# A change to a kernel

A Trainium2 kernel in raw Bass. Each change is traced through the code before it is run; then its result is given, and at the end why.

## The inputs

From the reference program:

~~~python
kernel_name = 'mk_gnn_preln_d2_gnn_r8_5cfd81'
~~~

The reference program's inputs, by name, type and shape:

~~~text
x: float32 [6250, 128]
src: int32 [206250]
dst: int32 [206250]
edge_attr_128: float32 [206250, 128]
edge_weight: float32 [206250]
L0_gnn_kernel: float32 [128, 128]
L0_gnn_bias: float32 [128]
L1_gnn_W_fwd: float32 [256, 128]
L1_gnn_b_fwd: float32 [128]
L1_gnn_W_back: float32 [256, 128]
L1_gnn_b_back: float32 [128]
L1_gnn_gamma: float32 [128]
L1_gnn_beta: float32 [128]
~~~

## The kernel

This version passes the check below. Parts that the changes do not touch are left out, as marked.

~~~python
from contextlib import ExitStack
import numpy as np
import concourse.bass as bass
from concourse import mybir
F32 = mybir.dt.float32
BF16 = mybir.dt.bfloat16
I32 = mybir.dt.int32
ALU = mybir.AluOpType
ACT = mybir.ActivationFunctionType
AX_X = mybir.AxisListType.X
N = 6250
E = 206250
F = 128
P = 128
NP, NT = 125, 50
J = 8
GE = P * J
NG = 2 * -(-E // (2 * GE))
EP = NG * GE
FULL = E // GE
TAILP, TAILJ = divmod(E - FULL * GE, J)
PADKEY = N
SPARE = N + 1
ROWS = 6400
REC = 4
K = 8
LN_EPS = 1e-5
# ... lines 28 to 30 left out
SLOTS = 64
STEP = 4
NEAR = E // STEP + 1
TILES = ROWS // P
HI = -(-N // P)
SUPER = TILES // 2
PAIRS = P
HH = 2 * HI
ROUND = 12582912.0
def semaphores(nc, ctx, prefix):
    taken = []
    def sem(name):
        taken.append(nc.alloc_semaphore(prefix + name))
        return taken[-1]
    def clear():
        nc.clear_and_free_semaphores(taken)
        nc.all_engine_barrier()
    ctx.callback(clear)
    return sem
class Net:
    pass
def setup_and_degrees(nc, d):
    with ExitStack() as ctx:
        sb = lambda name, shape, dt=F32: ctx.enter_context(nc.sbuf_tensor(name, shape, dt))
        sem = semaphores(nc, ctx, "setup_")
# ... lines 56 to 75 left out
        stat = sb("stat", [NP, 3, NT])
        src_f, dst_f, rel_f, w = (rec[:, :, r, :] for r in range(REC))
        hist, hist_dst, spread = d.bank[0:3]
        edges_in = sem("edges_in")
        x_in = sem("x_in")
        zeroed = sem("zeroed")
# ... lines 82 to 84 left out
        done = sem("done")
# ... lines 86 to 90 left out
        var_ready = sem("var_ready")
        std_ready = sem("std_ready")
# ... lines 93 to 95 left out
        sums_ready, mean_ready, scale_ready, normed = sem("sums_ready"), sem("mean_ready"), sem("scale_ready"), sem("normed")
        hot_used = sem("hot_used")
        step = sem("step")
        stored = sem("stored")
        cleared = sem("cleared")
        block = ctx.enter_context(nc.Block())
        @block.sync
        def _(sp):
            sp.dma_start(x[:], d.x.rearrange("(p t) f -> p t f", p=NP)).then_inc(x_in, 16)
            sp.wait_ge(pads, 3)
            for a, t in ((d.src, src_i[:]), (d.dst, dst_i[:]), (d.w, w)):
                sp.dma_start(t[:, 0:FULL, :], a[0:FULL * GE].rearrange("(g p j) -> p g j", p=P, j=J)).then_inc(edges_in, 16)
                at = FULL * GE
                sp.dma_start(t[0:TAILP, FULL, :], a[at:at + TAILP * J].rearrange("(p j) -> p j", j=J)).then_inc(edges_in, 16)
                sp.dma_start(t[TAILP:TAILP + 1, FULL, 0:TAILJ], a[at + TAILP * J:E].rearrange("(p j) -> p j", p=1)).then_inc(edges_in, 16)
            sp.wait_ge(rec_ready, 1)
            linear = lambda a: a.rearrange("(g p j) -> p g j", p=P, j=J)
            for a, t in ((d.src_i, src_i[:]), (d.dst_i, dst_i[:]), (d.src_f, src_f), (d.dst_f, dst_f), (d.rel_f, rel_f)):
                sp.dma_start(linear(a), t).then_inc(stored, 16)
            sp.dma_start(d.rec.rearrange("g p r -> p g r"), rec[:].rearrange("p g r j -> p g (r j)")).then_inc(stored, 16)
            sp.wait_ge(stored, 16 * 6)
            sp.dma_start(d.near, bass.AP(d.src_f.tensor, 0, [[STEP, NEAR], [1, SLOTS]])).then_inc(stored, 16)
            sp.wait_ge(zeroed, 1)
# ... lines 119 to 123 left out
            for t in (d.g, d.h1):
                sp.dma_start(t[N:ROWS, :].rearrange("(p r) f -> p (r f)", r=2), zeros[0:(ROWS - N) // 2, 0:2 * F]).then_inc(cleared, 16)
            sp.wait_ge(g_ready, 1)
            sp.dma_start(d.g[0:N, :].rearrange("(p t) f -> p t f", p=NP), xc[:]).then_inc(stored, 16)
            sp.wait_ge(stored, 16 * 8)
            sp.wait_ge(cleared, 16 * (5 * len(d.cleared) + 2))
        @block.gpsimd
        def _(pool):
            nc.gpsimd.memset(d.ident[:], 0.0).then_inc(ident_ready, 1)
            nc.gpsimd.memset(d.ones[:], 1.0).then_inc(iota_ready, 1)
            nc.gpsimd.iota(iota_i[:], pattern=[[1, P]], base=0, channel_multiplier=0).then_inc(iota_ready, 1)
            nc.gpsimd.iota(d.part_i[:], pattern=[[0, J]], base=0, channel_multiplier=1).then_inc(iota_ready, 1)
            pool.wait_ge(ident_ready, 1)
            nc.gpsimd.affine_select(out=d.ident[:], in_=d.ident[:], compare_op=ALU.not_equal, fill=1.0, base=0,
                                    pattern=[[-1, P]], channel_multiplier=1).then_inc(ident_ready, 1)
            pool.wait_ge(ident_ready, 2)
            nc.gpsimd.memset(d.attr_sums[:], 0.0).then_inc(ident_ready, 1)
            nc.gpsimd.memset(zeros[:], 0.0).then_inc(zeroed, 1)
        @block.scalar
        def _(act):
            act.wait_ge(x_in, 16)
            for t in range(NT):
                nc.scalar.activation(xc[:, t, :], x[:, t, :], ACT.Copy, accum_out=stat[:, 0, t:t + 1]).then_inc(sums_ready, 1)
            act.wait_ge(mean_ready, 1)
            for t in range(NT):
                nc.scalar.activation(xc[:, t, :], x[:, t, :], ACT.Square, bias=stat[:, 0, t:t + 1], accum_out=stat[:, 1, t:t + 1]).then_inc(sums_ready, 1)
            act.wait_ge(var_ready, 1)
            nc.scalar.activation(stat[:, 2, :], stat[:, 1, :], ACT.Sqrt).then_inc(std_ready, 1)
            act.wait_ge(scale_ready, 1)
            for t in range(NT):
                nc.scalar.activation(xc[:, t, :], x[:, t, :], ACT.Relu, bias=stat[:, 0, t:t + 1], scale=stat[:, 1, t:t + 1]).then_inc(normed, 1)
            act.wait_ge(var_ready, 2)
            nc.scalar.activation(stat[:, 2, :], deg[:], ACT.Sqrt).then_inc(std_ready, 1)
        @block.vector
        def _(dve):
            count = [0]
            def link(ins):
                count[0] += 1
                ins.then_inc(done, 1)
                dve.wait_ge(done, count[0])
# ... lines 164 to 170 stand in the diff
            link(nc.vector.tensor_copy(d.part[:], d.part_i[:]))
            nc.vector.tensor_tensor(d.before_me[:], d.iota[:], d.part[:, 0:1].to_broadcast([P, P]), ALU.is_lt)
            link(nc.vector.tensor_scalar(d.spare[:], d.part[:], float(SPARE), None, ALU.add))
            dve.wait_ge(edges_in, 16 * 9)
            nc.vector.tensor_copy(src_f, src_i[:])
            nc.vector.tensor_copy(dst_f, dst_i[:]).then_inc(dst_ready, 1)
            dve.wait_ge(dst_ready, 1)
            for m, node in enumerate((src_f, dst_f)):
                link(nc.vector.tensor_scalar(row_f[:], node, 1.0 / NT, 0.5 / NT - 0.5, ALU.mult, ALU.add))
                link(nc.vector.tensor_scalar(row_f[:], row_f[:], ROUND, ROUND, ALU.add, ALU.subtract))
                nc.vector.tensor_copy(row_of[:, m, :, :], row_f[:])
                link(nc.vector.scalar_tensor_tensor(col_of[:, m, :, :], row_f[:], -float(NT), node, ALU.mult, ALU.add))
            link(nc.vector.tensor_copy(w_parts[:, 0, :, :], w))
            link(nc.vector.tensor_tensor(row_f[:], w, w_parts[:, 0, :, :], ALU.subtract))
            link(nc.vector.tensor_copy(w_parts[:, 1, :, :], row_f[:]))
            link(nc.vector.tensor_tensor(w_parts[:, 2, :, :], row_f[:], w_parts[:, 1, :, :], ALU.subtract))
            link(nc.vector.tensor_copy(numbers[:], d.iota[:].unsqueeze(2).to_broadcast([P, P, WJ])))
# ... lines 188 to 190 left out
            nc.vector.tensor_tensor(rel_f, dst_f, base_b[:].unsqueeze(2).to_broadcast([P, NG, J]), ALU.subtract).then_inc(rec_ready, 1)
# ... lines 192 to 198 left out
            nc.vector.tensor_scalar(stat[:, 0, :], stat[:, 0, :], -1.0 / F, None, ALU.mult).then_inc(mean_ready, 1)
            dve.wait_ge(sums_ready, 2 * NT)
            nc.vector.tensor_scalar(stat[:, 1, :], stat[:, 1, :], 1.0 / F, LN_EPS, ALU.mult, ALU.add).then_inc(var_ready, 1)
            dve.wait_ge(std_ready, 1)
            link(nc.vector.reciprocal(stat[:, 1, :], stat[:, 2, :]))
            nc.vector.tensor_tensor(stat[:, 0, :], stat[:, 0, :], stat[:, 1, :], ALU.mult).then_inc(scale_ready, 1)
            dve.wait_ge(wide_summed, 1)
            nc.vector.tensor_scalar(d.windowed[:], spread[0:1, 256:257], 0.5, None, ALU.is_lt)
            def one_hots(i, h):
# ... lines 208 to 215 left out
                for part in range(3):
                    last = nc.vector.tensor_tensor(col_w[:, h, part, :, :], col_w[:, h, 3, :, :],
                                                   pair(w_parts[:, part, :, :]).to_broadcast([P, NT, WJ]), ALU.mult)
                last.then_inc(hot_ready, 1)
# ... lines 220 to 241 left out
        def _(pe):
# ... lines 243 to 260 left out
def edge_pass(nc, d, name, rows_from, row_at, key_row, tables, weighted=False, attr=False, window_sums=False):
    width = tables[0].shape[1]
    windowed = row_at is None
    key_lin = (d.src_f, d.dst_f)[key_row]
    with ExitStack() as ctx:
        sb = lambda nm, shape, dt=F32: ctx.enter_context(nc.sbuf_tensor(f"{name}_{nm}", shape, dt))
        sem = semaphores(nc, ctx, name + "_")
# ... lines 268 to 270 left out
        earlier = sb("earlier", [P, J, P])
        before = sb("before", [P, J])
# ... lines 273 to 286 left out
        B = 4
        bank, row_bank, win_bank = d.bank[0:B], d.bank[4:6], d.bank[6:8]
# ... lines 289 to 298 left out
        row_ready = sem("row_ready")
# ... lines 300 to 308 left out
        block = ctx.enter_context(nc.Block())
# ... lines 310 to 320 left out
        def _(sp):
            def half(i, h, first):
# ... lines 323 to 394 left out
        def _(dve):
            def add_window(g, h):
# ... lines 397 to 400 left out
                at = bass.ds(base, P)
                nc.vector.tensor_tensor(d.attr_sums[:, at], d.attr_sums[:, at], win_bank[h][:, 0:P], ALU.add).then_inc(window_added, 1)
            def half(i, h, first):
# ... lines 404 to 440 left out
        def _(pe):
            def half(i, h, first):
# ... lines 443 to 463 left out
                for j in range(J):
# ... lines 465 to 470 left out
                    last = nc.tensor.matmul(bank[j % B][:, 0:F], same[:, h, j, :], pay[:, h, j, :], start=True, stop=True)
                    if attr:
                        last = nc.tensor.matmul(bank[j % B][:, F:2 * F], same[:, h, j, :], attrs[:, h, j, :], start=True, stop=True)
                    last.then_inc(summed, 1)
# ... lines 475 to 479 left out
        def _(act):
            def half(i, h, first):
                g = 2 * i + h
                def make_pay(j):
# ... lines 484 to 489 left out
                    if windowed:
                        act.wait_ge(row_ready, J * g + j + 1)
                        row = row_bank[j % 2][:, 0:F]
                    else:
                        act.wait_ge(rows_in[h][j], 16 * (i + 1))
                        row = rows[:, h, j, :]
                    if weighted:
                        nc.scalar.activation(pay[:, h, j, :], row, ACT.Copy, scale=rec[:, h, 3, j:j + 1]).then_inc(paid, 1)
                    else:
                        nc.scalar.copy(pay[:, h, j, :], row).then_inc(paid, 1)
                make_pay(0)
                for j in range(J):
                    make_pay(j + 1)
                    act.wait_ge(summed, J * g + j + 1)
                    if not first:
                        act.wait_ge(added[j % K], 16 * (per_table * (g - 2) + j // K + 1))
                    nc.scalar.copy(sums[:, h, j, :], bank[j % B][:, 0:width]).then_inc(staged, 1)
            loop(act, half)
def gcn_nodes(nc, d):
# ... lines 509 to 620 stand in the diff
        tile_cnt_b = sb("tile_cnt_b", [TILES, P])
        after_me = sb("after_me", [P, P])
# ... lines 623 to 655 stand in the diff
            pool.sem_inc(turns, 1)
            for t in range(TILES):
                nc.gpsimd.indirect_dma_start(
                    out=near[:, t, :], out_offset=None, in_=d.near,
                    in_offset=bass.IndirectOffsetOnAxis(ap=near_row_i[:, t:t + 1], axis=0)).then_inc(near_in, 16)
        @block.vector
        def _(dve):
            count = [0]
            def link(ins):
# ... lines 665 to 732 stand in the diff
        sem = semaphores(nc, ctx, "ds_")
        QN = WJ
        GOES = PAIRS // QN
        PB = 4
        BATCHES = PAIRS // PB
        PER_GO = QN // PB
        HB = 4
        BLOCKS = -(-HI // HB)
        src_sums = sb("src_sums", [F, TILES * P])
        parts = sb("parts", [P, TILES, 3, F], BF16)
        now = sb("now", [P, 2, 2, 3, F], BF16)
        counts = sb("counts", [P, 2, HI, 2, P], BF16)
        turned = sb("turned", [P, 2, 2, HB * P], BF16)
        lo_hot = sb("lo_hot", [P, 2, P, QN], BF16)
        hi_hot = sb("hi_hot", [P, 2, HH, QN], BF16)
# ... lines 748 to 750 left out
        pair_bank, row_bank, back_bank = d.bank[0:2], d.bank[2:4], d.bank[6:8]
        turn_bank = [b[:].bitcast(BF16) for b in d.bank[4:6]]
        h1_in, ready, done, parts_ready, src_zeroed = sem("h1_in"), sem("ready"), sem("done"), sem("parts_ready"), sem("src_zeroed")
# ... lines 754 to 756 left out
        turn_ready, turn_copied = sem("turn_ready"), sem("turn_copied")
        back_ready, src_added = sem("back_ready"), sem("src_added")
        row_ready, row_copied = sem("row_ready"), sem("row_copied")
        row_stored = [sem(f"row_stored{h}") for h in range(2)]
        now_ready, src_stored, store_turns = sem("now_ready"), sem("src_stored"), sem("store_turns")
        block = ctx.enter_context(nc.Block())
# ... lines 763 to 765 left out
        def loop(eng, pair_of_tiles, peeled=0):
            pair_of_tiles(0, 0, True, False)
            pair_of_tiles(0, 1, True, False)
            last = SUPER // 2 - peeled
# ... lines 770 to 777 left out
        def _(sp):
            sp.dma_start(src_sums[:].rearrange("p (t f) -> p t f", f=F), d.h1.rearrange("(t p) f -> p t f", p=P)).then_inc(h1_in, 16)
            def store(i, h, first, last):
                t = 2 * i + h
                sp.wait_ge(row_copied, t + 1)
                sp.sem_inc(store_turns, 1)
                sp.dma_start(d.row_t[:, bass.ds(t * 2 * P, 2 * P)], row_stage[:, h, :]).then_inc(row_stored[h], 16)
            loop(sp, store)
            sp.wait_ge(src_added, SUPER * BLOCKS)
            sp.dma_start(d.src_t[:, 0:N], src_sums[:, 0:N]).then_inc(src_stored, 16)
            sp.wait_ge(src_stored, 16)
            for h in range(2):
                sp.wait_ge(row_stored[h], 16 * ((SUPER + 1 - h) // 2))
        @block.gpsimd
        def _(pool):
            pool.wait_ge(parts_ready, 1)
            def take(i, h, first, last):
                t = 2 * i + h
                if not first:
                    pool.wait_ge(counts_used, t - 1)
                nc.gpsimd.tensor_copy(now[:, h, :, :, :], parts[:, bass.ds(2 * t, 2), :, :]).then_inc(now_ready, 1)
            loop(pool, take)
        @block.vector
        def _(dve):
            count = [0]
            def link(ins):
                count[0] += 1
                ins.then_inc(done, 1)
                dve.wait_ge(done, count[0])
# ... lines 807 to 816 left out
            h1 = src_sums[:].rearrange("p (t f) -> p t f", f=F)
# ... lines 818 to 827 left out
            def add(i, h, first, last):
                t = 2 * i + h
                for b in range(BLOCKS):
# ... lines 831 to 836 left out
                    here = src_sums[:, b * HB * P:b * HB * P + n]
# ... lines 838 to 843 left out
        def _(pe):
            def pairs(t, h, batch, first=False):
                go, at = divmod(batch, PER_GO)
# ... lines 847 to 850 left out
                for c in range(PB):
                    q = at * PB + c
                    last = nc.tensor.matmul(pair_bank[batch % 2][:, c * HH:(c + 1) * HH], lo_hot[:, go % 2, :, q], hi_hot[:, go % 2, :, q],
# ... lines 854 to 862 left out
            def products(i, h, first, last):
# ... lines 864 to 867 left out
                def turn(b):
                    if b >= BLOCKS:
                        return
                    u, v = BLOCKS * t + b, (BLOCKS * h + b) % 2
                    if not (first and h == 0 and b < 2):
                        pe.wait_ge(turn_copied, u - 1)
                    for half in range(2):
                        for k in range(wide(b)):
                            at = (half * HB + k) * P
                            ins = nc.tensor.transpose(turn_bank[v][:, at:at + P], counts[:, h, b * HB + k, half, :], ident_b[:])
                    ins.then_inc(turn_ready, 1)
                turn(0)
                for b in range(BLOCKS):
                    turn(b + 1)
                    for k in range(wide(b)):
                        tile = b * HB + k
                        for s in range(3):
                            ins = nc.tensor.matmul(row_bank[h][:, 0:2 * P], parts[:, tile, s, :],
# ... lines 886 to 939 left out
def turn_tables(nc, d, name, tables, outs):
    with ExitStack() as ctx:
        sb = lambda nm, shape, dt=F32: ctx.enter_context(nc.sbuf_tensor(f"{name}_{nm}", shape, dt))
        sem = semaphores(nc, ctx, name + "_")
        M = len(outs)
        part = sb("part", [P, K, M * F])
        total = sb("total", [P, M * F])
        stage = sb("stage", [P, M, P])
        loaded, added, turned, folded, stored = sem("loaded"), sem("added"), sem("turned"), sem("folded"), sem("stored")
        store_turns = sem("store_turns")
        turn = d.bank[0:M]
        block = ctx.enter_context(nc.Block())
        @block.sync
        def _(sp):
            def block_of_rows(b):
                at = bass.ds(b * P, P)
                for k in range(K):
                    sp.dma_start(part[:, k, :], tables[k][at, 0:M * F]).then_inc(loaded, 16)
                sp.wait_ge(folded, M * (b + 1))
                sp.sem_inc(store_turns, 1)
                for m, out in enumerate(outs):
                    sp.dma_start(out[:, at], stage[:, m, :]).then_inc(stored, 16)
            block_of_rows(0)
            with sp.Fori(1, ROWS // P) as b:
                block_of_rows(b)
            sp.wait_ge(stored, 16 * M * (ROWS // P))
        @block.vector
        def _(dve):
            with dve.Fori(0, ROWS // P) as b:
                dve.wait_ge(loaded, 16 * K * (b + 1))
                nc.vector.reduce_sum(total[:], part[:].rearrange("p k f -> p f k"), AX_X).then_inc(added, 1)
        @block.tensor
        def _(pe):
            with pe.Fori(0, ROWS // P) as b:
                pe.wait_ge(added, b + 1)
                for m in range(M):
                    last = nc.tensor.transpose(turn[m][:, 0:P], total[:, m * F:(m + 1) * F], d.ident[:])
                last.then_inc(turned, 1)
        @block.scalar
        def _(act):
            def keep(b, first):
                act.wait_ge(turned, b + 1)
                if not first:
                    act.wait_ge(stored, 16 * M * b)
                for m in range(M):
                    nc.scalar.copy(stage[:, m, :], turn[m][:, 0:P]).then_inc(folded, 1)
            keep(0, True)
            with act.Fori(1, ROWS // P) as b:
                keep(b, False)
def relational_sums(nc, d):
    with ExitStack() as ctx:
        sb = lambda nm, shape, dt=F32: ctx.enter_context(nc.sbuf_tensor("n2a_" + nm, shape, dt))
        sem = semaphores(nc, ctx, "n2a_")
        HT = NT // 2
        acc = sb("acc", [NP, 2, HT, F])
        part = sb("part", [NP, 2, HT, F])
# ... lines 996 to 999 left out
        bias = sb("bias", [NP, 2, F])
        scratch = sb("scratch", [NP, 2, F])
        turned, prod = d.bank[0:2], d.bank[2:4]
        w_in, sums_in = sem("w_in"), sem("sums_in")
        acc_in = sem("acc_in")
        part_in = [sem(f"part_in{b}") for b in range(2)]
        part_used = sem("part_used")
        turn_ready, turn_copied = sem("turn_ready"), sem("turn_copied")
        prod_ready, prod_used = sem("prod_ready"), sem("prod_used")
        agg_ready, stored = sem("agg_ready"), sem("stored")
        block = ctx.enter_context(nc.Block())
# ... lines 1011 to 1035 left out
        def _(dve):
# ... lines 1037 to 1044 left out
            for r in range(2):
                if r:
                    dve.wait_ge(stored, 16 * r)
                for tt in range(HT):
# ... lines 1049 to 1053 left out
                    last = nc.vector.scalar_tensor_tensor(agg[:, tt, :], bias[:, 1, :], d.cnt_dst[:, t:t + 1], scratch[:, t % 2, :], ALU.mult, ALU.add)
# ... lines 1055 to 1058 left out
        def _(pe):
            pe.wait_ge(w_in, 16 * 6)
            pe.wait_ge(sums_in, 16 * 3)
            def turn(t):
                r, tt = divmod(t, HT)
                if t >= NT:
                    return
                if tt == 0:
                    pe.wait_ge(part_used, (K - 1) * (r + 1))
                if t >= 2:
                    pe.wait_ge(turn_copied, t - 1)
                nc.tensor.transpose(turned[t % 2][:, 0:NP], acc[:, r, tt, :], d.ident[0:NP, 0:NP]).then_inc(turn_ready, 1)
# ... lines 1071 to 1081 left out
        def _(act):
            for t in range(NT):
                act.wait_ge(turn_ready, t + 1)
                if t >= 2:
                    act.wait_ge(prod_ready, t - 1)
                nc.scalar.copy(turn_sb[:, t % 2, :], turned[t % 2][:, 0:NP]).then_inc(turn_copied, 1)
def last_nodes(nc, d):
    with ExitStack() as ctx:
        sb = lambda name, shape, dt=F32: ctx.enter_context(nc.sbuf_tensor("n2_" + name, shape, dt))
        sem = semaphores(nc, ctx, "n2_")
        agg = sb("agg", [NP, NT, F])
        h1 = sb("h1", [NP, NT, F])
        x1 = sb("x1", [NP, NT, F])
# ... lines 1095 to 1097 left out
        stat = sb("stat", [NP, 3, NT])
        agg_in, loaded, done = sem("agg_in"), sem("loaded"), sem("done")
        var_ready, std_ready = sem("var_ready"), sem("std_ready")
        out_ready, stored = sem("out_ready"), sem("stored")
        block = ctx.enter_context(nc.Block())
        nodes = lambda t: t[0:N, :].rearrange("(p t) f -> p t f", p=NP)
        @block.sync
        def _(sp):
            sp.dma_start(agg[:], nodes(d.agg)).then_inc(agg_in, 16)
            sp.dma_start(h1[:], nodes(d.h1)).then_inc(loaded, 16)
            sp.dma_start(x1[:], nodes(d.x1)).then_inc(loaded, 16)
            for a, t in ((d.gamma, gamma), (d.beta, beta)):
                sp.dma_start(t[:], a.rearrange("(o f) -> o f", o=1).to_broadcast([NP, F])).then_inc(loaded, 16)
            sp.wait_ge(out_ready, 1)
            sp.dma_start(nodes(d.out), work[:]).then_inc(stored, 16)
            sp.wait_ge(stored, 16)
        @block.scalar
        def _(act):
            act.wait_ge(var_ready, 1)
            nc.scalar.activation(stat[:, 2, :], stat[:, 1, :], ACT.Sqrt).then_inc(std_ready, 1)
        @block.vector
        def _(dve):
            count = [0]
            def link(ins):
                count[0] += 1
                ins.then_inc(done, 1)
                dve.wait_ge(done, count[0])
            per_node = lambda r: stat[:, r, :].unsqueeze(2).to_broadcast([NP, NT, F])
# ... lines 1126 to 1138 left out
            nc.vector.tensor_scalar(stat[:, 1, :], stat[:, 1, :], 1.0 / F, LN_EPS, ALU.mult, ALU.add).then_inc(var_ready, 1)
            dve.wait_ge(std_ready, 1)
# ... lines 1141 to 1144 left out
            nc.vector.tensor_tensor(work[:], agg[:], x1[:], ALU.add).then_inc(out_ready, 1)
def program(nc, d):
    dram = lambda name, shape, dt=F32: nc.dram_tensor(name, shape, dt).ap()
    d.src_i, d.dst_i = dram("src_pad", (EP,), I32), dram("dst_pad", (EP,), I32)
    d.src_f, d.dst_f, d.rel_f = dram("src_key", (EP,)), dram("dst_key", (EP,)), dram("dst_offset", (EP,))
    d.rec = dram("edge_records", (NG, P, REC * J))
    d.g, d.h1, d.x1 = dram("g", (ROWS, F)), dram("h1", (ROWS, F)), dram("x1", (ROWS, F))
    d.agg, d.count_dst = dram("agg", (ROWS, F)), dram("count_dst", (N,))
    d.near = dram("near", (NEAR, SLOTS))
    d.attr_t, d.row_t, d.src_t = dram("attr_sums_t", (F, ROWS)), dram("row_sums_t", (F, ROWS)), dram("src_sums_t", (F, ROWS))
    d.tab_gcn = [dram(f"gcn_sums{k}", (ROWS, 2 * F)) for k in range(K)]
    d.tab_rows = [dram(f"row_sums{k}", (ROWS, F)) for k in range(K)]
    d.tab_dst = [dram(f"dst_sums{k}", (ROWS, 2 * F)) for k in range(K)]
    d.cleared = d.tab_gcn + d.tab_rows + d.tab_dst
    with ExitStack() as ctx:
        sb = lambda name, shape, dt=F32: ctx.enter_context(nc.sbuf_tensor(name, shape, dt))
        d.dinv = sb("dinv", [NP, NT])
        d.cnt = sb("cnt", [NP, NT])
        d.cnt_src, d.cnt_dst = sb("cnt_src", [NP, NT]), sb("cnt_dst", [NP, NT])
        d.ident = sb("ident", [P, P])
        d.ones = sb("ones", [P, P])
        d.iota = sb("iota", [P, P])
        d.part_i = sb("part_i", [P, J], I32)
        d.part = sb("part", [P, J])
        d.before_me = sb("before_me", [P, P])
        d.spare = sb("spare", [P, J])
        d.base_i = sb("base_i", [1, NG], I32)
        d.windowed = sb("windowed", [1, 1], I32)
        d.dense = sb("dense", [1, 1], I32)
        d.lo = sb("lo", [P, SUPER, PAIRS], BF16)
        d.hi = sb("hi", [P, SUPER, PAIRS], BF16)
        d.bank = [ctx.enter_context(nc.psum_tensor(f"bank{b}", [P, 512], F32)) for b in range(8)]
        with nc.sbuf_tensor("attr_sums", [F, ROWS], F32) as d.attr_sums:
            setup_and_degrees(nc, d)
# ... lines 1179 to 1188 stand in the diff
        with nc.Else():
            edge_pass(nc, d, "rs", d.h1, d.dst_i, 0, d.tab_rows)
            edge_pass(nc, d, "rd", d.h1, d.src_i, 1, d.tab_dst, attr=True)
            turn_tables(nc, d, "by_src", d.tab_rows, (d.src_t,))
            turn_tables(nc, d, "by_dst", d.tab_dst, (d.row_t, d.attr_t))
        relational_sums(nc, d)
        last_nodes(nc, d)
INPUTS = {"x": "x", "src": "src", "dst": "dst", "edge_attr_128": "edge_attr", "edge_weight": "w", "L0_gnn_kernel": "kernel",
          "L0_gnn_bias": "bias", "L1_gnn_W_fwd": "w_fwd", "L1_gnn_b_fwd": "b_fwd", "L1_gnn_W_back": "w_back",
          "L1_gnn_b_back": "b_back", "L1_gnn_gamma": "gamma", "L1_gnn_beta": "beta"}
def kernel(**inputs):
    import concourse.bacc as bacc
    from concourse.bass_utils import run_bass_kernel_spmd as run
    nc = bacc.Bacc("TRN2", target_bir_lowering=False, num_devices=1)
    d = Net()
    arrays = {}
    for name, short in INPUTS.items():
        a = np.ascontiguousarray(inputs[name])
        arrays[f"in_{name}"] = a
        d.__dict__[short] = nc.dram_tensor(f"in_{name}", a.shape, mybir.dt.from_np(a.dtype), kind="ExternalInput").ap()
    d.out = nc.dram_tensor("out", (N, F), F32, kind="ExternalOutput").ap()
    program(nc, d)
    return run(nc, [arrays], core_ids=[0]).results[0]["out"]
~~~

## The check

Each version is built for the chip and then run in the instruction-level simulator with its race detector on. The run must end, and the outputs must be finite and agree with the reference within bounds. A version can fail by a data race, a semaphore race, a deadlock, NaN or inf, wrong values, a read of memory that it has not written, or a refusal by the build. The simulator fills memory that was never written with NaN and refuses most reads of bytes that still belong to an earlier tile.

## Change 1, to the kernel above

~~~diff
--- before.py
+++ after.py
@@ -164,7 +164,6 @@
             nc.vector.memset(src_i[:, FULL:, :], PADKEY).then_inc(pads, 1)
             nc.vector.memset(dst_i[:, FULL:, :], PADKEY).then_inc(pads, 1)
             nc.vector.memset(w[:, FULL:, :], 0.0).then_inc(pads, 1)
-            nc.vector.memset(d.dense[:], 0)
             nc.vector.memset(deg[:], 1.0)
             dve.wait_ge(iota_ready, 3)
             nc.vector.tensor_copy(d.iota[:], iota_i[:])
@@ -509,112 +508,20 @@
     with ExitStack() as ctx:
         sb = lambda name, shape, dt=F32: ctx.enter_context(nc.sbuf_tensor("n1_" + name, shape, dt))
         sem = semaphores(nc, ctx, "n1_")
+        HT = NT // 2
+        PB = 3
         acc = sb("acc", [NP, NT, F])
-        part = sb("part", [NP, 2, NT, F])
+        part = sb("part", [NP, PB, HT, F])
         x = sb("x", [NP, NT, F])
-        tile = sb("tile", [NP, 2, F])
+        scaled = sb("scaled", [NP, 2, F])
         accT = sb("accT", [F, 2, NP])
+        squares = sb("squares", [NP, 2, F])
         w = sb("w", [F, F])
         bias = sb("bias", [NP, F])
         stat = sb("stat", [NP, 3, NT])
-        turned = d.bank[0:2]
-        prod = d.bank[2:4]
-        acc_in, x_in, w_in = sem("acc_in"), sem("x_in"), sem("w_in")
-        part_in = [sem(f"part_in{b}") for b in range(2)]
-        part_used = sem("part_used")
-        done = sem("done")
-        agg_ready = sem("agg_ready")
-        turn_ready = sem("turn_ready")
-        accT_ready = sem("accT_ready")
-        prod_ready = sem("prod_ready")
-        prod_used = sem("prod_used")
-        x1_part = sem("x1_part")
-        x1_ready = sem("x1_ready")
-        var_ready = sem("var_ready")
-        std_ready = sem("std_ready")
-        h_ready = sem("h_ready")
-        stored = sem("stored")
-        block = ctx.enter_context(nc.Block())
-        nodes = lambda t: t[0:N, :].rearrange("(p t) f -> p t f", p=NP)
-        @block.sync
-        def _(sp):
-            sp.dma_start(acc[:], nodes(d.g)).then_inc(acc_in, 16)
-            for k, t in enumerate(d.tab_gcn):
-                if k >= 2:
-                    sp.wait_ge(part_used, k - 1)
-                sp.dma_start(part[:, k % 2, :, :], nodes(t)[:, :, 0:F]).then_inc(part_in[k % 2], 16)
-            sp.dma_start(w[:], d.kernel).then_inc(w_in, 16)
-            sp.dma_start(bias[:], d.bias.rearrange("(o f) -> o f", o=1).to_broadcast([NP, F])).then_inc(w_in, 16)
-            sp.dma_start(x[:], nodes(d.x)).then_inc(x_in, 16)
-            sp.wait_ge(x1_ready, 1)
-            sp.dma_start(nodes(d.x1), x[:]).then_inc(stored, 16)
-            sp.wait_ge(h_ready, 1)
-            sp.dma_start(nodes(d.h1), acc[:]).then_inc(stored, 16)
-            sp.wait_ge(stored, 32)
-        @block.vector
-        def _(dve):
-            count = [0]
-            def link(ins):
-                count[0] += 1
-                ins.then_inc(done, 1)
-                dve.wait_ge(done, count[0])
-            dve.wait_ge(acc_in, 16)
-            for k in range(K):
-                dve.wait_ge(part_in[k % 2], 16 * (k // 2 + 1))
-                nc.vector.tensor_tensor(acc[:], acc[:], part[:, k % 2, :, :], ALU.add).then_inc(part_used, 1)
-                dve.wait_ge(part_used, k + 1)
-            dve.wait_ge(w_in, 32)
-            dve.wait_ge(x_in, 16)
-            with dve.Fori(0, NT // 2) as i:
-                for b in range(2):
-                    t = 2 * i + b
-                    nc.vector.tensor_scalar(tile[:, b, :], acc[:, bass.ds(t, 1), :].rearrange("p a f -> p (a f)"),
-                                            d.dinv[:, bass.ds(t, 1)], None, ALU.mult).then_inc(agg_ready, 1)
-                    dve.wait_ge(prod_ready, t + 1)
-                    nc.vector.tensor_tensor(part[:, b, 0, :], prod[b][0:NP, 0:F], bias[:], ALU.add).then_inc(prod_used, 1)
-                    dve.wait_ge(prod_used, t + 1)
-                    last = nc.vector.scalar_tensor_tensor(x[:, bass.ds(t, 1), :].rearrange("p a f -> p (a f)"), part[:, b, 0, :], 0.0,
-                                                          x[:, bass.ds(t, 1), :].rearrange("p a f -> p (a f)"), ALU.max, ALU.add)
-                    last.then_inc(x1_part, 1)
-            dve.wait_ge(x1_part, NT)
-            link(nc.vector.reduce_sum(stat[:, 0, :], x[:], AX_X))
-            nc.vector.tensor_scalar(stat[:, 0, :], stat[:, 0, :], 1.0 / F, None, ALU.mult).then_inc(x1_ready, 1)
-            dve.wait_ge(x1_ready, 1)
-            link(nc.vector.tensor_tensor(acc[:], x[:], stat[:, 0, :].unsqueeze(2).to_broadcast([NP, NT, F]), ALU.subtract))
-            link(nc.vector.tensor_tensor(part[:, 0, :, :], acc[:], acc[:], ALU.mult))
-            link(nc.vector.reduce_sum(stat[:, 1, :], part[:, 0, :, :], AX_X))
-            nc.vector.tensor_scalar(stat[:, 1, :], stat[:, 1, :], 1.0 / F, LN_EPS, ALU.mult, ALU.add).then_inc(var_ready, 1)
-            dve.wait_ge(std_ready, 1)
-            link(nc.vector.reciprocal(stat[:, 0, :], stat[:, 2, :]))
-            link(nc.vector.tensor_tensor(acc[:], acc[:], stat[:, 0, :].unsqueeze(2).to_broadcast([NP, NT, F]), ALU.mult))
-            nc.vector.tensor_scalar(acc[:], acc[:], 0.0, None, ALU.max).then_inc(h_ready, 1)
-        @block.tensor
-        def _(pe):
-            pe.wait_ge(w_in, 32)
-            with pe.Fori(0, NT // 2) as i:
-                for b in range(2):
-                    t = 2 * i + b
-                    pe.wait_ge(agg_ready, t + 1)
-                    nc.tensor.transpose(turned[b][:, 0:NP], tile[:, b, :], d.ident[0:NP, 0:NP]).then_inc(turn_ready, 1)
-                    pe.wait_ge(accT_ready, t + 1)
-                    nc.tensor.matmul(prod[b][0:NP, 0:F], accT[:, b, :], w[:], start=True, stop=True).then_inc(prod_ready, 1)
-                    pe.wait_ge(prod_used, t + 1)
-        @block.scalar
-        def _(act):
-            with act.Fori(0, NT // 2) as i:
-                for b in range(2):
-                    t = 2 * i + b
-                    act.wait_ge(turn_ready, t + 1)
-                    nc.scalar.copy(accT[:, b, :], turned[b][:, 0:NP]).then_inc(accT_ready, 1)
-            act.wait_ge(var_ready, 1)
-            nc.scalar.activation(stat[:, 2, :], stat[:, 1, :], ACT.Sqrt).then_inc(std_ready, 1)
-def incoming_edges(nc, d):
-    with ExitStack() as ctx:
-        sb = lambda nm, shape, dt=F32: ctx.enter_context(nc.sbuf_tensor("in_" + nm, shape, dt))
-        sem = semaphores(nc, ctx, "in_")
-        SP_, SC = NP, E // NP
-        one = sb("one", [SP_, SC])
-        next_one = sb("next_one", [SP_, SC])
+        EC = E // NP
+        one = sb("one", [NP, EC])
+        next_one = sb("next_one", [NP, EC])
         cnt_tp = sb("cnt_tp", [TILES, P])
         cnt_pt = sb("cnt_pt", [P, TILES])
         tile_cnt = sb("tile_cnt", [TILES, 1])
@@ -623,33 +530,63 @@
         start = sb("start", [P, TILES])
         near_row = sb("near_row", [P, TILES])
         near_row_i = sb("near_row_i", [P, TILES], I32)
-        first = sb("first", [P, TILES])
-        end = sb("end", [P, TILES])
+        first_at = sb("first_at", [P, TILES])
+        end_at = sb("end_at", [P, TILES])
         bad = sb("bad", [P, 2])
         near = sb("near", [P, TILES, SLOTS])
         hi = sb("hi", [P, TILES, SLOTS])
         outside = sb("outside", [P, TILES, SLOTS])
         outside2 = sb("outside2", [P, TILES, SLOTS])
-        attr_stored, cnt_stored, cnt_in, dst_in = sem("attr_stored"), sem("cnt_stored"), sem("cnt_in"), sem("dst_in")
-        zeroed, done, cnt_ready, cnt_turned, cnt_copied = sem("zeroed"), sem("done"), sem("cnt_ready"), sem("cnt_turned"), sem("cnt_copied")
+        place_bank, prod, small = d.bank[0:4], d.bank[5:7], d.bank[7]
+        turned = (d.bank[4], d.bank[7])
+        turned_at = lambda t: turned[t % 2][:, 0:NP]
+        cnt_turn, start_bank, bad_sum = small[:, 0:TILES], small[:, P:P + TILES], small[0:1, 2 * P:2 * P + 1]
+        batches = [(t, min(t + 4, SUPER)) for t in range(0, SUPER, 4)]
+        acc_in = [sem(f"acc_in{r}") for r in range(2)]
+        part_in = [sem(f"part_in{b}") for b in range(PB)]
+        x_in, w_in, part_used, done = sem("x_in"), sem("w_in"), sem("part_used"), sem("done")
+        turn_ready, accT_ready, prod_ready, prod_used = sem("turn_ready"), sem("accT_ready"), sem("prod_ready"), sem("prod_used")
+        x1_ready, mean_ready, squared, var_ready = sem("x1_ready"), sem("mean_ready"), sem("squared"), sem("var_ready")
+        std_ready, scale_ready, h_ready, stored = sem("std_ready"), sem("scale_ready"), sem("h_ready"), sem("stored")
+        cnt_stored, cnt_in, dst_in = sem("cnt_stored"), sem("cnt_in"), sem("dst_in")
+        zeroed, cnt_ready, cnt_turned, cnt_copied = sem("zeroed"), sem("cnt_ready"), sem("cnt_turned"), sem("cnt_copied")
         start_ready, row_ready, bad_ready, bad_summed = sem("start_ready"), sem("row_ready"), sem("bad_ready"), sem("bad_summed")
         turns, near_in, places_ready = sem("turns"), sem("near_in"), sem("places_ready")
-        turned, copied = sem("turned"), sem("copied")
-        small, bank = d.bank[4:7], d.bank[0:4]
-        batches = [(t, min(t + 4, SUPER)) for t in range(0, SUPER, 4)]
+        places_turned, places_copied = sem("places_turned"), sem("places_copied")
         block = ctx.enter_context(nc.Block())
+        nodes = lambda t: t[0:N, :].rearrange("(p t) f -> p t f", p=NP)
+        half = lambda t, r: t[:, r * HT:(r + 1) * HT, :]
         @block.sync
         def _(sp):
+            def load_part(n):
+                r, k = divmod(n, K)
+                if n >= PB:
+                    sp.wait_ge(part_used, n - PB + 1)
+                sp.dma_start(part[:, n % PB, :, :], half(nodes(d.tab_gcn[k]), r)[:, :, 0:F]).then_inc(part_in[n % PB], 16)
             sp.dma_start(d.count_dst.rearrange("(p t) -> p t", p=NP), d.cnt_dst[:]).then_inc(cnt_stored, 16)
             for at, t in ((0, one), (1, next_one)):
-                sp.dma_start(t[:], d.dst_f[at:at + E].rearrange("(p c) -> p c", p=SP_)).then_inc(dst_in, 16)
+                sp.dma_start(t[:], d.dst_f[at:at + E].rearrange("(p c) -> p c", p=NP)).then_inc(dst_in, 16)
+            sp.dma_start(half(acc, 0), half(nodes(d.g), 0)).then_inc(acc_in[0], 16)
             sp.wait_ge(cnt_stored, 16)
             sp.wait_ge(zeroed, 1)
             whole, rest = divmod(N, P)
             sp.dma_start(cnt_tp[0:whole, :], d.count_dst[0:whole * P].rearrange("(t p) -> t p", p=P)).then_inc(cnt_in, 16)
             sp.dma_start(cnt_tp[whole:whole + 1, 0:rest], d.count_dst[whole * P:N].rearrange("(t p) -> t p", t=1)).then_inc(cnt_in, 16)
-            sp.dma_start(d.attr_t, d.attr_sums[:]).then_inc(attr_stored, 16)
-            sp.wait_ge(attr_stored, 16)
+            for n in range(K):
+                load_part(n)
+            sp.dma_start(w[:], d.kernel).then_inc(w_in, 16)
+            sp.dma_start(bias[:], d.bias.rearrange("(o f) -> o f", o=1).to_broadcast([NP, F])).then_inc(w_in, 16)
+            sp.dma_start(x[:], nodes(d.x)).then_inc(x_in, 16)
+            sp.dma_start(half(acc, 1), half(nodes(d.g), 1)).then_inc(acc_in[1], 16)
+            for n in range(K, 2 * K):
+                load_part(n)
+            sp.dma_start(d.attr_t, d.attr_sums[:]).then_inc(stored, 16)
+            sp.wait_ge(x1_ready, NT)
+            sp.dma_start(nodes(d.x1), x[:]).then_inc(stored, 16)
+            for r in range(2):
+                sp.wait_ge(h_ready, HT * (r + 1))
+                sp.dma_start(half(nodes(d.h1), r), half(acc, r)).then_inc(stored, 16)
+            sp.wait_ge(stored, 16 * 4)
         @block.gpsimd
         def _(pool):
             pool.wait_ge(row_ready, 1)
@@ -665,68 +602,143 @@
                 count[0] += 1
                 ins.then_inc(done, 1)
                 dve.wait_ge(done, count[0])
-            nc.vector.memset(cnt_tp[:], 0.0).then_inc(zeroed, 1)
-            nc.vector.memset(bad[:], 0.0)
-            nc.vector.tensor_scalar(after_me[:], d.iota[:], d.part[:, 0:1], None, ALU.is_gt)
-            dve.wait_ge(dst_in, 32)
-            link(nc.vector.tensor_tensor(one[:], next_one[:], one[:], ALU.subtract))
-            link(nc.vector.tensor_reduce(bad[0:SP_, 0:1], one[:], AX_X, ALU.min))
-            link(nc.vector.tensor_scalar(bad[0:SP_, 0:1], bad[0:SP_, 0:1], -0.5, None, ALU.is_lt))
-            dve.wait_ge(cnt_in, 32)
-            link(nc.vector.reduce_sum(tile_cnt[:], cnt_tp[:], AX_X))
-            nc.vector.tensor_copy(tile_cnt_b[:], tile_cnt[:].to_broadcast([TILES, P])).then_inc(cnt_ready, 1)
-            dve.wait_ge(cnt_turned, 1)
-            nc.vector.tensor_copy(cnt_pt[:], small[0][:, 0:TILES]).then_inc(cnt_copied, 1)
-            dve.wait_ge(cnt_copied, 1)
-            dve.wait_ge(start_ready, 1)
-            link(nc.vector.tensor_copy(start[:], small[1][:, 0:TILES]))
-            link(nc.vector.tensor_scalar(near_row[:], start[:], 1.0 / STEP, 0.5 / STEP - 0.5, ALU.mult, ALU.add))
-            link(nc.vector.tensor_scalar(near_row[:], near_row[:], ROUND, ROUND, ALU.add, ALU.subtract))
-            nc.vector.tensor_copy(near_row_i[:], near_row[:]).then_inc(row_ready, 1)
-            link(nc.vector.scalar_tensor_tensor(first[:], near_row[:], -float(STEP), start[:], ALU.mult, ALU.add))
-            link(nc.vector.tensor_tensor(end[:], first[:], cnt_pt[:], ALU.add))
-            link(nc.vector.tensor_reduce(bad[:, 1:2], end[:], AX_X, ALU.max))
-            link(nc.vector.tensor_scalar(bad[:, 1:2], bad[:, 1:2], SLOTS + 0.5, None, ALU.is_gt))
-            nc.vector.tensor_tensor(bad[:, 0:1], bad[:, 0:1], bad[:, 1:2], ALU.max).then_inc(bad_ready, 1)
-            dve.wait_ge(bad_summed, 1)
-            nc.vector.tensor_scalar(d.dense[:], small[2][0:1, 0:1], 0.5, None, ALU.is_lt)
-            place = d.iota[:, 0:SLOTS].unsqueeze(1).to_broadcast([P, TILES, SLOTS])
-            per_node = lambda t: t[:].unsqueeze(2).to_broadcast([P, TILES, SLOTS])
-            nc.vector.tensor_tensor(outside[:], place, per_node(first), ALU.is_lt)
-            link(nc.vector.tensor_tensor(outside2[:], place, per_node(end), ALU.is_ge))
-            link(nc.vector.tensor_tensor(outside[:], outside[:], outside2[:], ALU.add))
-            dve.wait_ge(near_in, 16 * TILES)
-            link(nc.vector.tensor_scalar(hi[:], near[:], 1.0 / P, 0.5 / P - 0.5, ALU.mult, ALU.add))
-            link(nc.vector.tensor_scalar(hi[:], hi[:], ROUND, ROUND, ALU.add, ALU.subtract))
-            nc.vector.scalar_tensor_tensor(near[:], hi[:], -float(P), near[:], ALU.mult, ALU.add)
-            link(nc.vector.scalar_tensor_tensor(outside[:], outside[:], float(P // 2), hi[:], ALU.mult, ALU.add))
-            for b in range(2):
-                last = nc.vector.tensor_scalar(hi[:, b:TILES:2, :], outside[:, b:TILES:2, :], 2.0, float(b), ALU.mult, ALU.add)
-                last.then_inc(places_ready, 1)
+            def starts():
+                nc.vector.memset(cnt_tp[:], 0.0).then_inc(zeroed, 1)
+                nc.vector.memset(bad[:], 0.0)
+                nc.vector.tensor_scalar(after_me[:], d.iota[:], d.part[:, 0:1], None, ALU.is_gt)
+                dve.wait_ge(dst_in, 32)
+                link(nc.vector.tensor_tensor(one[:], next_one[:], one[:], ALU.subtract))
+                link(nc.vector.tensor_reduce(bad[0:NP, 0:1], one[:], AX_X, ALU.min))
+                link(nc.vector.tensor_scalar(bad[0:NP, 0:1], bad[0:NP, 0:1], -0.5, None, ALU.is_lt))
+                dve.wait_ge(cnt_in, 32)
+                link(nc.vector.reduce_sum(tile_cnt[:], cnt_tp[:], AX_X))
+                nc.vector.tensor_copy(tile_cnt_b[:], tile_cnt[:].to_broadcast([TILES, P])).then_inc(cnt_ready, 1)
+                dve.wait_ge(cnt_turned, 1)
+                nc.vector.tensor_copy(cnt_pt[:], cnt_turn).then_inc(cnt_copied, 1)
+                dve.wait_ge(cnt_copied, 1)
+                dve.wait_ge(start_ready, 1)
+                link(nc.vector.tensor_copy(start[:], start_bank))
+                link(nc.vector.tensor_scalar(near_row[:], start[:], 1.0 / STEP, 0.5 / STEP - 0.5, ALU.mult, ALU.add))
+                link(nc.vector.tensor_scalar(near_row[:], near_row[:], ROUND, ROUND, ALU.add, ALU.subtract))
+                nc.vector.tensor_copy(near_row_i[:], near_row[:]).then_inc(row_ready, 1)
+                link(nc.vector.scalar_tensor_tensor(first_at[:], near_row[:], -float(STEP), start[:], ALU.mult, ALU.add))
+                link(nc.vector.tensor_tensor(end_at[:], first_at[:], cnt_pt[:], ALU.add))
+                link(nc.vector.tensor_reduce(bad[:, 1:2], end_at[:], AX_X, ALU.max))
+                link(nc.vector.tensor_scalar(bad[:, 1:2], bad[:, 1:2], SLOTS + 0.5, None, ALU.is_gt))
+                nc.vector.tensor_tensor(bad[:, 0:1], bad[:, 0:1], bad[:, 1:2], ALU.max).then_inc(bad_ready, 1)
+                dve.wait_ge(bad_summed, 1)
+                link(nc.vector.tensor_copy(stat[0:1, 0, 0:1], d.windowed[:]))
+                link(nc.vector.tensor_scalar(stat[0:1, 1, 0:1], bad_sum, 0.5, None, ALU.is_lt))
+                link(nc.vector.tensor_tensor(stat[0:1, 0, 0:1], stat[0:1, 0, 0:1], stat[0:1, 1, 0:1], ALU.mult))
+                link(nc.vector.tensor_copy(d.dense[:], stat[0:1, 0, 0:1]))
+            def places():
+                place = d.iota[:, 0:SLOTS].unsqueeze(1).to_broadcast([P, TILES, SLOTS])
+                per_node = lambda t: t[:].unsqueeze(2).to_broadcast([P, TILES, SLOTS])
+                nc.vector.tensor_tensor(outside[:], place, per_node(first_at), ALU.is_lt)
+                link(nc.vector.tensor_tensor(outside2[:], place, per_node(end_at), ALU.is_ge))
+                link(nc.vector.tensor_tensor(outside[:], outside[:], outside2[:], ALU.add))
+                dve.wait_ge(near_in, 16 * TILES)
+                link(nc.vector.tensor_scalar(hi[:], near[:], 1.0 / P, 0.5 / P - 0.5, ALU.mult, ALU.add))
+                link(nc.vector.tensor_scalar(hi[:], hi[:], ROUND, ROUND, ALU.add, ALU.subtract))
+                nc.vector.scalar_tensor_tensor(near[:], hi[:], -float(P), near[:], ALU.mult, ALU.add)
+                link(nc.vector.scalar_tensor_tensor(outside[:], outside[:], float(P // 2), hi[:], ALU.mult, ALU.add))
+                for b in range(2):
+                    last = nc.vector.tensor_scalar(hi[:, b:TILES:2, :], outside[:, b:TILES:2, :], 2.0, float(b), ALU.mult, ALU.add)
+                    last.then_inc(places_ready, 1)
+            def add_up(r):
+                dve.wait_ge(acc_in[r], 16)
+                for n in range(r * K, (r + 1) * K):
+                    dve.wait_ge(part_in[n % PB], 16 * (n // PB + 1))
+                    nc.vector.tensor_tensor(half(acc, r), half(acc, r), part[:, n % PB, :, :], ALU.add).then_inc(part_used, 1)
+                    dve.wait_ge(part_used, n + 1)
+            def products(r):
+                for t in range(r * HT, (r + 1) * HT):
+                    dve.wait_ge(prod_ready, t + 1)
+                    nc.vector.scalar_tensor_tensor(scaled[:, t % 2, :], prod[t % 2][0:NP, 0:F], d.dinv[:, t:t + 1], bias[:],
+                                                   ALU.mult, ALU.add).then_inc(prod_used, 1)
+                    dve.wait_ge(prod_used, t + 1)
+                    nc.vector.scalar_tensor_tensor(x[:, t, :], scaled[:, t % 2, :], 0.0, x[:, t, :], ALU.max, ALU.add,
+                                                   accum_out=stat[:, 0, t:t + 1]).then_inc(x1_ready, 1)
+                dve.wait_ge(x1_ready, HT * (r + 1))
+                here = slice(r * HT, (r + 1) * HT)
+                nc.vector.tensor_scalar(stat[:, 0, here], stat[:, 0, here], -1.0 / F, None, ALU.mult).then_inc(mean_ready, 1)
+            starts()
+            add_up(0)
+            dve.wait_ge(w_in, 32)
+            dve.wait_ge(x_in, 16)
+            products(0)
+            places()
+            add_up(1)
+            products(1)
+            dve.wait_ge(squared, NT)
+            nc.vector.tensor_scalar(stat[:, 1, :], stat[:, 1, :], 1.0 / F, LN_EPS, ALU.mult, ALU.add).then_inc(var_ready, 1)
+            dve.wait_ge(std_ready, 1)
+            link(nc.vector.reciprocal(stat[:, 1, :], stat[:, 2, :]))
+            dve.wait_ge(mean_ready, 2)
+            nc.vector.tensor_tensor(stat[:, 0, :], stat[:, 0, :], stat[:, 1, :], ALU.mult).then_inc(scale_ready, 1)
         @block.tensor
         def _(pe):
             pe.wait_ge(cnt_ready, 1)
-            nc.tensor.transpose(small[0][:, 0:TILES], cnt_tp[:], d.ident[0:TILES, 0:TILES]).then_inc(cnt_turned, 1)
+            nc.tensor.transpose(cnt_turn, cnt_tp[:], d.ident[0:TILES, 0:TILES]).then_inc(cnt_turned, 1)
             pe.wait_ge(cnt_copied, 1)
-            nc.tensor.matmul(small[1][:, 0:TILES], after_me[:], cnt_pt[:], start=True, stop=False)
-            nc.tensor.matmul(small[1][:, 0:TILES], tile_cnt_b[:], after_me[0:TILES, 0:TILES], start=False, stop=True).then_inc(start_ready, 1)
+            nc.tensor.matmul(start_bank, after_me[:], cnt_pt[:], start=True, stop=False)
+            nc.tensor.matmul(start_bank, tile_cnt_b[:], after_me[0:TILES, 0:TILES], start=False, stop=True).then_inc(start_ready, 1)
             pe.wait_ge(bad_ready, 1)
-            nc.tensor.matmul(small[2][0:1, 0:1], bad[:, 0:1], d.ones[:, 0:1], start=True, stop=True).then_inc(bad_summed, 1)
+            nc.tensor.matmul(bad_sum, bad[:, 0:1], d.ones[:, 0:1], start=True, stop=True).then_inc(bad_summed, 1)
+            def turn(t):
+                if t >= 2:
+                    pe.wait_ge(accT_ready, t - 1)
+                nc.tensor.transpose(turned_at(t), acc[:, t, :], d.ident[0:NP, 0:NP]).then_inc(turn_ready, 1)
+            def tiles(r):
+                pe.wait_ge(part_used, K * (r + 1))
+                turn(r * HT)
+                for t in range(r * HT, (r + 1) * HT):
+                    if t + 1 < (r + 1) * HT:
+                        turn(t + 1)
+                    if t >= 2:
+                        pe.wait_ge(prod_used, t - 1)
+                    pe.wait_ge(accT_ready, t + 1)
+                    nc.tensor.matmul(prod[t % 2][0:NP, 0:F], accT[:, t % 2, :], w[:], start=True, stop=True).then_inc(prod_ready, 1)
+            pe.wait_ge(w_in, 32)
+            tiles(0)
             pe.wait_ge(places_ready, 2)
             for n, (t0, t1) in enumerate(batches):
                 for m, what in enumerate((near, hi)):
                     if n >= 2:
-                        pe.wait_ge(copied, 2 * (n - 2) + m + 1)
+                        pe.wait_ge(places_copied, 2 * (n - 2) + m + 1)
                     for t in range(t0, t1):
-                        last = nc.tensor.transpose(bank[2 * m + n % 2][:, (t - t0) * P:(t - t0 + 1) * P],
+                        last = nc.tensor.transpose(place_bank[2 * m + n % 2][:, (t - t0) * P:(t - t0 + 1) * P],
                                                    what[:, 2 * t:2 * t + 2, :].rearrange("p b s -> p (b s)"), d.ident[:])
-                    last.then_inc(turned, 1)
+                    last.then_inc(places_turned, 1)
+            tiles(1)
         @block.scalar
         def _(act):
+            def turns_of(r):
+                for t in range(r * HT, (r + 1) * HT):
+                    act.wait_ge(turn_ready, t + 1)
+                    if t >= 2:
+                        act.wait_ge(prod_ready, t - 1)
+                    nc.scalar.copy(accT[:, t % 2, :], turned_at(t)).then_inc(accT_ready, 1)
+            def square(r):
+                act.wait_ge(mean_ready, r + 1)
+                for t in range(r * HT, (r + 1) * HT):
+                    if t >= 2:
+                        act.wait_ge(squared, t - 1)
+                    nc.scalar.activation(squares[:, t % 2, :], x[:, t, :], ACT.Square, bias=stat[:, 0, t:t + 1],
+                                         accum_out=stat[:, 1, t:t + 1]).then_inc(squared, 1)
+            turns_of(0)
             for n, (t0, t1) in enumerate(batches):
                 for m, kept in enumerate((d.lo, d.hi)):
-                    act.wait_ge(turned, 2 * n + m + 1)
-                    nc.scalar.copy(kept[:, t0:t1, :].rearrange("p t q -> p (t q)"), bank[2 * m + n % 2][:, 0:(t1 - t0) * P]).then_inc(copied, 1)
+                    act.wait_ge(places_turned, 2 * n + m + 1)
+                    nc.scalar.copy(kept[:, t0:t1, :].rearrange("p t q -> p (t q)"), place_bank[2 * m + n % 2][:, 0:(t1 - t0) * P]).then_inc(places_copied, 1)
+            square(0)
+            turns_of(1)
+            square(1)
+            act.wait_ge(var_ready, 1)
+            nc.scalar.activation(stat[:, 2, :], stat[:, 1, :], ACT.Sqrt).then_inc(std_ready, 1)
+            act.wait_ge(scale_ready, 1)
+            for t in range(NT):
+                nc.scalar.activation(acc[:, t, :], x[:, t, :], ACT.Relu, bias=stat[:, 0, t:t + 1], scale=stat[:, 1, t:t + 1]).then_inc(h_ready, 1)
 def dense_sums(nc, d):
     with ExitStack() as ctx:
         sb = lambda nm, shape, dt=F32: ctx.enter_context(nc.sbuf_tensor("ds_" + nm, shape, dt))
@@ -1179,10 +1191,9 @@
             windowed = nc.values_load(d.windowed[0:1, 0:1], min_val=0, max_val=1)
             with nc.If(windowed == 1):
                 edge_pass(nc, d, "gw", d.g, None, 0, d.tab_gcn, weighted=True, attr=True, window_sums=True)
-                incoming_edges(nc, d)
             with nc.Else():
                 edge_pass(nc, d, "gg", d.g, d.dst_i, 0, d.tab_gcn, weighted=True, attr=True)
-        gcn_nodes(nc, d)
+            gcn_nodes(nc, d)
         dense = nc.values_load(d.dense[0:1, 0:1], min_val=0, max_val=1)
         with nc.If(dense == 1):
             dense_sums(nc, d)
~~~

### Trace

1. The diff, in order.
 - Setup loses `memset(d.dense[:], 0)`, which had no increment.
 - `gcn_nodes` is rewritten and absorbs `incoming_edges`. SBUF gains `part [NP, 3, 25, F]`, `scaled`, `squares` and the former `in_` buffers. PSUM becomes `place_bank` 0-3, `turned` (4, 7), `prod` 5-6 and `small` 7.
 - SP: half loads of `acc`, sixteen part loads, and stores of `attr_t`, `x1` and two halves of `h1`.
 - DVE: `starts`, `add_up`, `products`, `places`. PE: `turn`, `tiles`, batches. ACT: `turns_of`, `square`, place copies, a final Relu.
 - `program` calls `gcn_nodes` on both branches, inside the scope of `attr_sums`.

2. Does it fit in SBUF?
 - `acc` 25600, `part` 3·25·512 = 38400, `x` 25600: 89600 bytes.
 - `scaled` 1024, `accT` 1000, `squares` 1024, `w` 512, `bias` 512, `stat` 600: 94272.
 - `one` and `next_one` at 6600 each: 107472. Small count buffers are 2748: 110220. Four `[P, 50, 64]` buffers at 12800: 161420.
 - Persistent buffers are 800 + 2048 + 96 + 808 + 8 + 12800 = 16560, and `attr_sums` is 25600. The total is 203580.
 - The Trainium skill's SBUF page gives about 208 KiB, 212992 bytes, usable. About 9 KiB remains, so it fits.

3. Who writes `d.dense` now? `link(nc.vector.tensor_copy(d.dense[:], stat[0:1, 0, 0:1]))` runs on both branches, before `values_load(d.dense...)`. Its inputs are `d.windowed`, written in setup, and `bad_sum < 0.5`. Each of the four steps is linked, the product is 0 or 1, and only one operand is in PSUM. The first row of `stat` serves as scratch. Every later writer of those cells follows these links, directly on DVE or through `mean_ready` on ACT. Closed.

4. Can the gather leave `d.near` on the non-windowed branch? `start` is a sum of counts, at most E = 206250. Then 206250/4 + 0.125 - 0.5 = 51562.125, which rounds to 51562. `NEAR` is 51563, so row 51562 is the last legal one. Its slots end at 4·51562 + 64 = 206312, below EP = 206848. Unsorted keys may spoil the places, but `dense` is then 0.

5. Bank 7 holds `cnt_turn` (columns 0-49), `start_bank` (128-177), `bad_sum` (256), and the odd turns (0-124). Can a PE write meet a DVE read there?
 - The `start_bank` matmuls wait for `cnt_copied`, so the count read has ended.
 - The `bad_sum` matmul waits for `bad_ready`, incremented after the linked copy of `start_bank`. Its `start=True` clears bits of a finished group only.
 - The first odd turn, t = 1, comes after `pe.wait_ge(part_used, K * (r + 1))` = 8. Those increments come from `add_up(0)`, after the linked read of `bad_sum`.
 All uses are ordered.

6. Turn pipeline, by hand.
 - t = 0: turn(0) into bank 4, turn(1) into bank 7, then matmul 0 waits for `accT_ready` 1.
 - t = 1: turn(2) waits for `accT_ready` 1, so bank 4 has been read. Matmul 1 writes bank 6.
 - t = 2: the matmul waits for `prod_used` 1, so DVE has read bank 5. ACT copy 2 into `accT[:, 0]` waits for `prod_ready` 1, so matmul 0 has finished with it.
 - t = 24: no turn(25), since 25 < 25 is false. ACT needs 25 turns in `turns_of(0)` and gets 25.
 - t = 25: turn(25) waits for `accT_ready` 24, so copy 23 on bank 7 is done. The matmul waits for `prod_used` 24 and `accT_ready` 26.
 - t = 49: turn(50) is excluded, and waits end at `prod_used` 48 and `accT_ready` 50.
 Engines meet a bank only after the matching wait.

7. Part slots. Load n waits for `part_used` n - 2, which means the add of n - 3 on the same slot has ended. n = 3 waits for 1, n = 8 for 6, n = 15 for 13. DVE waits `16 * (n // PB + 1)`: n = 0 gives 16, n = 8 on slot 2 gives 48, n = 15 on slot 0 gives 96. Slot 0 has loads 0, 3, 6, 9, 12, 15, six in all. The DMA page warns that two DMAs in flight on one semaphore can satisfy a partial wait. Here a slot's next load is issued only after the previous one was consumed, so that case does not occur. `acc_in` has one semaphore per half; `w_in`, `dst_in`, `cnt_in` and `stored` are waited only at their full totals.

8. Is there a cycle among the engines?
 - SP waits for `zeroed` from the first DVE instruction, then loads counts and parts. Part 7 needs `part_used` 5.
 - `starts()` needs `dst_in`, `cnt_in` and PE's three early results. None depends on weights, and PE waits for `w_in` only after `bad_sum`.
 - `add_up(0)` needs no PE work, so SP reaches `w`, `bias`, `x` and `acc` half 1.
 - `products(0)` pairs with `tiles(0)` and `turns_of(0)`. `places()` needs `near_in` 800 from Pool, whose gathers need only `row_ready`. PE then waits for `places_ready` 2, and ACT is already at the place copies.
 - ACT's `square(0)` needs `mean_ready` 1, given before `places()`. `turns_of(1)` follows it, then `square(1)` needs `mean_ready` 2 and DVE waits for `squared` 50.
 - SP's load 11 needs `part_used` 9, from `add_up(1)`, whose `acc` half was issued earlier.
 No wait closes a cycle.

9. Place batches: 25 tiles give seven batches, the last with one. Batch 2 waits for `places_copied` 1 and 2 before reusing its banks, batch 6 for 9 and 10. ACT waits for `places_turned` 1 through 14, and PE gives 14. Banks 0-3 are not touched by `turned` or `prod`.

10. Overlaps of `x`, `stat` and `acc`. `square(0)` reads `x` half 0 and writes `stat[:, 1, 0:25]`; DVE's `products(1)` works on half 1 and `stat[:, 0, 25:50]`: disjoint bytes. `squares` reuse waits for `squared` t - 1. `add_up(1)` writes `acc` half 1, and before `part_used` 16 PE reads only half 0. The final Relu overwrites `acc` after `scale_ready`, which follows `mean_ready` 2 and hence all fifty matmuls and their turns. The half-0 `h1` store starts at `h_ready` 25, and ACT thereafter writes only half 1. ACT and the `x1` store both only read `x`.

11. Is the new `accum_out` on `scalar_tensor_tensor` sound? Both later operations are `max` then `add`, and the sum is wanted of the written row. The mean update waits for `x1_ready` 25 or 50 first, which the vector page's warning about same-engine reads requires. The first operation has one PSUM input, `prod`, with `dinv` and `bias` in SBUF at partition 0. The Trainium skill describes accumulator outputs on DVE but does not list this instruction for them, so a small doubt remains.

12. Arithmetic. `dinv * (acc @ w) + bias` equals the old scaling of rows before the product. `stat[:, 0]` becomes minus the mean, Square with that bias gives squared deviations, and the variance gets 1/F and epsilon. `stat[:, 0] * stat[:, 1]` is minus mean over deviation, so Relu(x·rstd + that) is the old result. The read of `stat[:, 1]` comes after a linked reciprocal, and ACT's read comes after `scale_ready`.

13. Does `attr_t` keep its contents? The store is now made on both branches. It reads `attr_sums` while they are still allocated, and `sp.wait_ge(stored, 16 * 4)` covers it with the other three stores. On the non-dense path `turn_tables` rewrites `attr_t` in a later block.

14. Weighing: no ordering, count, space or value fault was found. The riskiest new access is the odd turn into bank 7, where DVE had been reading `bad_sum`. The wait `pe.wait_ge(part_used, K * (r + 1))` closes it, since `add_up(0)` follows the linked read. The accumulator output of step 11 is the only remaining doubt. The forecast is a pass.

Verdict before the run: it passes the check (chance of passing: 88 in 100).

### Result

The version passed the check.

## Why change 1 passed

A near version failed with a data race:

~~~text
PsumBankConflict: PSUM bank conflict (core 0): Activation READ(bank4) and the earlier PE WRITE(bank4) both use PSUM bank 4, partitions 0-31, and nothing orders them: the earlier instruction is PE instruction #9704 and engine Activation is only synchronized with PE instructions through #9703.
Prior Instruction I-4134 :  PE Matmult out=[dt.float32@bank4_set+128:[[512, 128], [1, 125]]] in=[dt.float32@ident_set:[[128, 125], [1, 125]], dt.float32@n1_acc_set+128:[[6400, 125], [1, 128]]] start_tensor_calc=True stop_tensor_calc=True is_transpose=True tile_size=(128, 128) tile_position=(0, 0)  update:S[n1_turn_ready]++1
[cut]
~~~

From that version to this one:

~~~diff
--- before.py
+++ after.py
@@ -538,6 +538,7 @@
         outside = sb("outside", [P, TILES, SLOTS])
         outside2 = sb("outside2", [P, TILES, SLOTS])
-        place_bank, turned, prod, small = d.bank[0:4], d.bank[4], d.bank[5:7], d.bank[7]
-        turned_at = lambda t: turned[:, (t % 2) * P:(t % 2) * P + NP]
+        place_bank, prod, small = d.bank[0:4], d.bank[5:7], d.bank[7]
+        turned = (d.bank[4], d.bank[7])
+        turned_at = lambda t: turned[t % 2][:, 0:NP]
         cnt_turn, start_bank, bad_sum = small[:, 0:TILES], small[:, P:P + TILES], small[0:1, 2 * P:2 * P + 1]
         batches = [(t, min(t + 4, SUPER)) for t in range(0, SUPER, 4)]
~~~

The easiest place to break is the one-ahead transpose. `turn(t + 1)` is issued while ACT may still be copying turn t, because `if t >= 2: pe.wait_ge(accT_ready, t - 1)` makes turn(1) wait for no copy and turn(2) only for copy 0. What keeps it right is `turned = (d.bank[4], d.bank[7])` with `turned[t % 2][:, 0:NP]`: PE writes one bank while ACT reads the other, and a bank is reused only after `accT_ready` t - 1, which covers the copy two turns back.

The near version put both parities in `d.bank[4]`, at `(t % 2) * P`. Its message shows the PE transpose at `bank4_set+128`, an odd turn, against an ACT read of bank 4, with ACT synchronized only through #9703, one PE instruction short of #9704. The read is likely the copy of the preceding even turn; the message does not print it. The columns are disjoint, but the rule goes by bank and quadrant. The Trainium skill's PSUM page states it, and the message applies it to bank 4, partitions 0-31.

Moving odd turns to bank 7 is safe: `pe.wait_ge(part_used, K * (r + 1))` comes after DVE's linked read of `bad_sum`, and `prod` uses banks 5 and 6.

The trace in hindsight. The forecast was right. Step 6 decided it: turn(0) goes to bank 4, turn(1) to bank 7, and each bank is reused only after its copy. Step 5 closed the price of that choice, the sharing of bank 7. Step 14 ranked bank 7 as riskiest, while the near run shows the split of parities over two banks was what mattered; step 6 had covered it. The sums recount: 203580 bytes, row 51562, six loads on slot 0, seven batches. The pass settles step 11's doubt about `accum_out` for build and simulator only; on a chip it is not run.

To carry over. When PE runs a transpose ahead of the ACT copy that drains the previous one, check that the two buffers lie in different PSUM banks, not merely in different columns of one bank. If the second bank is shared with other work, find the wait that ends that work first.
